# A change to a kernel

A Trainium2 kernel in raw Bass. Each change is traced through the code before it is run; then its result is given, and at the end why.

## The kernel

This version passes the check below. Parts that the changes do not touch are left out, as marked.

~~~python
import concourse.bass as bass
from concourse import mybir
from contextlib import ExitStack
def gnn_moe_block(nc, x, src, dst, eps, g_w1, g_b1, g_w2, g_b2, gamma, beta,
                  wg, bg, e_w1, e_b1, e_w2, e_b2, out):
    fp32 = mybir.dt.float32
    i32 = mybir.dt.int32
    ALU = mybir.AluOpType
    ACT = mybir.ActivationFunctionType
    AX = mybir.AxisListType
    N, D = x.shape
    E = src.shape[0]
    NE, _, H = e_w1.shape
    GH = g_w1.shape[1]
    P = 128
    K = D // P
    GM = GH // P
    EM = H // P
    T = -(-N // P)
    NP = T * P
    LAST = N - (T - 1) * P
    CH = 4
    GE = CH * P
    G = -(-E // GE)
    GFULL = E // GE
    GREST = E - GFULL * GE
    W = 64
    SLOTS = 8
    BANKS = 4
    assert G % SLOTS == 0 and G <= P and GREST > 0
    FAR = 8192.0
    PIECE = 5
    NPIECE = T // PIECE
    MC = 256
    MG = -(-N // MC)
    AC = MG * MC
    MLAST = N - (MG - 1) * MC
    IT = G // SLOTS
    assert NP + W <= AC
    RT = 256
    RH = RT // P
    CAP = (-(-N // RT) + 1) * RT
    ROW = D + 4
    META = D
    BIG = 1.0e6
    BN_EPS = 1e-5
    WOPS = 7
    xn_dram = nc.dram_tensor("xn_dram", [NP, D], fp32, kind="Internal").ap()
    slots_dram = nc.dram_tensor("slots_dram", [NE * CAP, ROW], fp32, kind="Internal").ap()
    y_dram = nc.dram_tensor("y_dram", [2 * NP, D], fp32, kind="Internal").ap()
    ctx = ExitStack()
    with ctx:
        def sb(name, shape, dt=fp32):
            return ctx.enter_context(nc.sbuf_tensor(name, shape, dt))
        def sem(name):
            return ctx.enter_context(nc.semaphore(name))
        x_sb = sb("x_sb", [P, T, D])
        xn = sb("xn", [P, T, ROW])
        agg = sb("agg", [P, K, AC])
        ident = sb("ident", [P, P])
        ones = sb("ones", [P, P])
        upper = sb("upper", [P, P])
# ... lines 63 to 85 left out
        ahead = sb("ahead", [P, G])
        tab_mlp = sb("tab_mlp", [P, IT + 2], i32)
# ... lines 88 to 95 left out
        gw1 = xn_flat[:, 0:K * GH].rearrange("p (k h) -> p k h", h=GH)
        gw2 = xn_flat[:, K * GH:K * GH + GM * D].rearrange("p (m d) -> p m d", d=D)
        hid = xn_flat[:, K * GH + GM * D:K * GH + GM * D + GM * MC].rearrange("p (m c) -> p m c", c=MC)
# ... lines 99 to 102 left out
        NB = NE * EM + GM + 3 * K
# ... lines 104 to 107 left out
        bgb = sb("bgb", [P, NE])
# ... lines 109 to 111 left out
        lg = sb("lg", [P, T, NE])
        lg2 = sb("lg2", [P, T, NE])
        eqs = sb("eqs", [P, T, NE])
        m1 = sb("m1", [P, T, NE])
        m2 = sb("m2", [P, T, NE])
        msum = sb("msum", [P, T, NE])
        tot = sb("tot", [P, T, NE])
        incl = sb("incl", [P, T, NE])
        posn = sb("posn", [P, T, NE])
        v1 = sb("v1", [P, T])
        v2 = sb("v2", [P, T])
        r1 = sb("r1", [P, T])
        r2 = sb("r2", [P, T])
        ex = sb("ex", [P, T])
        w1v = sb("w1v", [P, T])
        w2v = sb("w2v", [P, T])
        valid = sb("valid", [P, T])
        novalid = sb("novalid", [P, T])
        posf = sb("posf", [P, 2, T])
        posi = sb("posi", [P, 2, T], i32)
        rank_e = sb("rank_e", [P, NE])
        eoff = sb("eoff", [P, NE])
        tok = sb("tok", [P, T])
# ... lines 135 to 137 left out
        tab_tile = sb("tab_tile", [P, NE + 1], i32)
# ... lines 139 to 154 left out
        ps = [ctx.enter_context(nc.psum_tensor(f"ps{b}", [P, 512], fp32)) for b in range(8)]
# ... lines 156 to 159 left out
        pads_set, x_pad_set, consts, pool_seq, dve_seq, act_seq = (
            sem(n) for n in ("pads_set", "x_pad_set", "consts", "pool_seq", "dve_seq", "act_seq"))
        dst_ready, src_ready, lists_T, table_ready, bias_T, bias_ready = (
            sem(n) for n in ("dst_ready", "src_ready", "lists_T", "table_ready", "bias_T", "bias_ready"))
        mv_ready, rstd_ready, xn_ready, xn_T, agg_set = (
            sem(n) for n in ("mv_ready", "rstd_ready", "xn_ready", "xn_T", "agg_set"))
        slot_free, idx_ready, near_ready, onehot_ready, win_mm, win_done = (
            sem(n) for n in ("slot_free", "idx_ready", "near_ready", "onehot_ready", "win_mm", "win_done"))
        rows_in = [sem(f"rows_in{s}") for s in range(SLOTS)]
        mm1_done, relu_done, mm2_done, h_done, bn_ready, bn_var, bn_rstd = (
            sem(n) for n in ("mm1_done", "relu_done", "mm2_done", "h_done", "bn_ready", "bn_var", "bn_rstd"))
        bn_applied, h_T, res_done, mv2_ready, rstd2_ready, xn2_ready, xn2_T, xT_ready, gate_done = (
            sem(n) for n in ("bn_applied", "h_T", "res_done", "mv2_ready", "rstd2_ready", "xn2_ready", "xn2_T",
                             "xT_ready", "gate_done"))
        diff_ready, exp_ready, mask_ready, rank_mm, route_ready, slots_in, pads_in = (
            sem(n) for n in ("diff_ready", "exp_ready", "mask_ready", "rank_mm", "route_ready", "slots_in", "pads_in"))
        xs_in, xs_T, xsT_ready, meta_ready, e_mm1, gelu_done, e_mm2, expert_done, wsel_ready, y_ready, ybuf_free = (
            sem(n) for n in ("xs_in", "xs_T", "xsT_ready", "meta_ready", "e_mm1", "gelu_done", "e_mm2",
                             "expert_done", "wsel_ready", "y_ready", "ybuf_free"))
        pe_waited = sem("pe_waited")
        pool_waited, shift_ready = sem("pool_waited"), sem("shift_ready")
        y_out, y_seq, bn_chunks = sem("y_out"), sem("y_seq"), sem("bn_chunks")
        y_in = [sem(f"y_in{q}") for q in range(NPIECE)]
        out_ready, out_stored = sem("out_ready"), sem("out_stored")
        block = ctx.enter_context(nc.Block())
        def rows_of(t0, t1):
            return slice(t0 * P, t1 * P)
        def piece_io(eng, sems, load, t0, t1, dram, tile):
            full = min(t1, T - 1)
            a, b = tile[:, t0:full, 0:D], dram[rows_of(t0, full), :].rearrange("(t p) d -> p t d", p=P)
            eng.dma_start(*((a, b) if load else (b, a))).then_inc(sems, 16)
            if t1 == T:
                a, b = tile[0:LAST, T - 1, 0:D], dram[(T - 1) * P:N, :]
                eng.dma_start(*((a, b) if load else (b, a))).then_inc(sems, 16)
        def table(eng, tab, i, lo, hi):
            return eng.value_load(tab[0:1, bass.ds(i, 1)], min_val=lo, max_val=hi)
        MAXSTEP = G * (NP // W + 1) + 1
        MAXTILE = NE * (-(-N // RT)) + 1
        def window(first, step, first_step, most):
            return nc.s_assert_within(first + (step - first_step) * W, 0, most,
                                      skip_runtime_bounds_check_because="a window starts at or before the last node")
        def extra_steps(eng, s0, s1, body):
            with eng.If(s1 > s0 + 1):
                with eng.Fori(s0 + 1, s1) as s:
                    body(s)
            eng.nop()
        def y_pair(t0, t1):
            second = agg[:, :, :].rearrange("p k n -> p (k n)")[:, 0:T * D].rearrange("p (t d) -> p t d", d=D)
            return xn[:, t0:t1, 0:D], second[:, t0:t1, :]
        def copy_xT(act, t):
            act.wait_ge(xn2_T, t + 1)
            if t >= 2:
                act.wait_ge(gate_done, t - 1)
            act.activation(xT[t % 2][:, :, :], ps[4 + t % 2][:, 0:K * P].rearrange("p (k c) -> p k c", c=P), ACT.Copy)\
               .then_inc(xT_ready, 1)
        def complete_columns(eng, i, body):
            n0 = table(eng, tab_mlp, IT + 1 - i, 0, MG)
            n1 = table(eng, tab_mlp, IT - i, 0, MG)
            with eng.If(n1 > n0):
                with eng.Fori(n0, n1) as n:
                    body(n)
            eng.nop()
        def remaining_columns(eng, body):
            n0 = table(eng, tab_mlp, 1, 0, MG)
            with eng.If(n0 < MG - 1):
                with eng.Fori(n0, MG - 1) as n:
                    body(n)
            eng.nop()
# ... lines 228 to 291 left out
        def _(pool):
# ... lines 293 to 317 left out
            pool.iota(tok[:, :], pattern=[[P, T]], base=0, channel_multiplier=1,
                      allow_small_or_imprecise_dtypes=True).then_inc(consts, 1)
            pool.memset(padrow[:, :, :], 0.0).then_inc(consts, 1)
            pool.wait_ge(consts, 11)
            pool.memset(padrow[:, :, META + 3:META + 4], BIG).then_inc(consts, 1)
            def row_scales(t0, t1, ready, count, done):
                pool.wait_ge(ready, count)
                pool.tensor_scalar(veps[:, t0:t1], mv[:, t0:t1, 1], BN_EPS, None, ALU.add).then_inc(pool_seq, 1)
                pool.tensor_scalar(nmean[:, t0:t1], mv[:, t0:t1, 0], -1.0, None, ALU.mult).then_inc(pool_seq, 1)
                pool.wait_ge(pool_seq, seq[0] + 2)
                pool.tensor_tensor(rstd[:, t0:t1], veps[:, t0:t1], halves[:, t0:t1], ALU.pow).then_inc(pool_seq, 1)
                seq[0] += 3
                pool.wait_ge(pool_seq, seq[0])
                pool.tensor_tensor(nbias[:, t0:t1], nmean[:, t0:t1], rstd[:, t0:t1], ALU.mult).then_inc(done, 1)
            seq = [5]
            for q in range(NPIECE):
                row_scales(q * PIECE, (q + 1) * PIECE, mv_ready, (q + 1) * PIECE, rstd_ready)
            pool.wait_ge(xn_stored, 16 * NPIECE)
            with pool.Fori(0, G // SLOTS) as i:
                for s in range(SLOTS):
                    pool.wait_ge(idx_ready, i * SLOTS + s + 1)
                    pool.sem_inc(pool_waited, 1)
                    for c in range(CH):
                        pool.indirect_dma_start(out=rows[s][:, c, :], out_offset=None, in_=xn_dram[:, :],
                                                in_offset=bass.IndirectOffsetOnAxis(ap=idx[s][:, c:c + 1], axis=0))\
                            .then_inc(rows_in[s], 16)
            pool.wait_ge(bn_var, K)
            pool.tensor_scalar(bnsh[:, :], bnmv[:, :, 1], BN_EPS, None, ALU.add).then_inc(pool_seq, 1)
            seq[0] += 1
            pool.wait_ge(pool_seq, seq[0])
            pool.tensor_tensor(bnsc[:, :], bnsh[:, :], halves[:, 0:K], ALU.pow).then_inc(bn_rstd, 1)
            for q in range(NPIECE):
                row_scales(q * PIECE, (q + 1) * PIECE, mv2_ready, (q + 1) * PIECE, rstd2_ready)
            pool.wait_ge(route_ready, 1)
            for t in range(T):
                for k in range(2):
                    pool.indirect_dma_start(out=slots_dram[:, :], in_=xn[:, t, :], in_offset=None,
                                            out_offset=bass.IndirectOffsetOnAxis(ap=posi[:, k, t:t + 1], axis=0),
                                            bounds_check=NE * CAP - 1, oob_is_err=False).then_inc(slots_in, 16)
            pool.sem_inc(ybuf_free, 1)
            for e in range(NE):
                j0 = table(pool, tab_tile, e, 1, MAXTILE)
                j1 = table(pool, tab_tile, e + 1, 1, MAXTILE)
                with pool.Fori(j0, j1) as j:
                    pool.wait_ge(y_ready, j)
                    pool.sem_inc(pool_waited, 1)
                    for a in range(RH):
                        pool.indirect_dma_start(out=y_dram[:, :], in_=ysb[:, a, :], in_offset=None,
                                                out_offset=bass.IndirectOffsetOnAxis(ap=desti[:, a:a + 1], axis=0),
                                                bounds_check=2 * NP - 1, oob_is_err=False).then_inc(y_out, 16)
                    pool.wait_ge(y_out, j * (16 * RH))
                    pool.sem_inc(ybuf_free, 1)
        @block.scalar
        def _(act):
            for b in range(2):
                act.dma_start(w1s[b][:, :, :], e_w1[b].rearrange("(k p) h -> p k h", p=P)).then_inc(l_w[b], 16)
                act.dma_start(w2s[b][:, :, :], e_w2[b].rearrange("(m p) d -> p m d", p=P)).then_inc(l_w[b], 16)
            act.dma_start(epsb[:, :], eps.rearrange("(a e) -> a e", a=1).broadcast_to((P, 1))).then_inc(l_small, 16)
            def normalise(t, ready, done):
                act.activation(xn[:, t, 0:D], x_sb[:, t, :], ACT.Identity,
                               bias=nbias[:, t:t + 1], scale=rstd[:, t:t + 1]).then_inc(done, 1)
# ... lines 379 to 384 left out
            with act.Fori(0, G // SLOTS) as i:
                for s in range(SLOTS):
                    g = i * SLOTS + s
                    s0 = table(act, tab_step, g, 1, MAXSTEP)
                    s1 = table(act, tab_step, g + 1, 1, MAXSTEP)
                    act.wait_ge(slot_free, g + 1)
                    act.activation(idx[s][:, :], srcT[:, bass.ds(g * CH, CH)], ACT.Copy).then_inc(idx_ready, 1)
                    def one_hot(step, shifts):
                        for c in range(CH):
                            act.activation(onehot[s][:, c, :], iota_w[:, :], ACT.Abs, bias=shifts(c)).then_inc(near_ready, 1)
                        act.wait_ge(near_ready, step * CH)
                        act.activation(onehot[s][:, :, :], onehot[s][:, :, :], ACT.Relu, scale=-1.0, bias=1.0)\
                           .then_inc(onehot_ready, 1)
                    def extra(step):
                        act.wait_ge(win_done, step)
                        k = nc.s_assert_within(step - s0, 0, NP // W - 1,
                                               skip_runtime_bounds_check_because="a span has at most NP / W windows")
                        act.activation(near_k[:, :], below[:, bass.ds(g * CH, CH)], ACT.Identity,
                                       bias=win_off[:, bass.ds(k, 1)]).then_inc(shift_ready, 1)
                        act.wait_ge(shift_ready, step)
                        one_hot(step, lambda c: near_k[:, c:c + 1])
# ... lines 406 to 411 left out
                    cols = slice(q * PIECE * P, (q + 1) * PIECE * P)
                    act.activation(agg[:, k, cols], agg[:, k, cols], ACT.Identity,
                                   bias=bnsh[:, k:k + 1], scale=bnsc[:, k:k + 1]).then_inc(bn_applied, 1)
            for q in range(NPIECE):
                act.wait_ge(rstd2_ready, q + 1)
                if q == 0:
                    act.wait_ge(xn_T, T)
                for t in range(q * PIECE, (q + 1) * PIECE):
                    normalise(t, rstd2_ready, xn2_ready)
                    if t >= 2:
                        copy_xT(act, t - 2)
            for t in range(T - 2, T):
                copy_xT(act, t)
            act.wait_ge(diff_ready, 1)
            act.activation(ex[:, :], v2[:, :], ACT.Exp).then_inc(exp_ready, 1)
            act.wait_ge(route_ready, 1)
            act.sem_inc(gelu_done, EM)
            for e in range(NE):
# ... lines 430 to 443 left out
        def _(dve):
            chain = [0]
            def link(ins):
                chain[0] += 1
                ins.then_inc(dve_seq, 1)
                dve.wait_ge(dve_seq, chain[0])
            dve.memset(x_sb[:, T - 1, :], 0.0).then_inc(x_pad_set, 1)
            dve.memset(agg[:, :, NP:AC], 0.0).then_inc(agg_set, 1)
            dve.wait_ge(l_edges, 64)
            dve.wait_ge(consts, 1)
            dve.tensor_copy(src_f[:, :], src_i[:, :]).then_inc(src_ready, 1)
            link(dve.tensor_copy(dst_f[:, :], dst_i[:, :]))
            dve.tensor_reduce(dminmax[:, 0:1], dst_f[:, :], AX.X, ALU.min).then_inc(dst_ready, 1)
            link(dve.scalar_tensor_tensor(out=dst_real[:, :], in0=dst_f[:, :], scalar=float(NP), in1=dst_f[:, :],
                                          op0=ALU.is_lt, op1=ALU.mult))
# ... lines 459 to 462 left out
            def row_stats(q, done):
                for t in range(q * PIECE, (q + 1) * PIECE):
                    ins = dve.bn_stats(stats[:, t, :], x_sb[:, t, :])
                link(ins)
                for t in range(q * PIECE, (q + 1) * PIECE):
                    dve.bn_aggr(mv[:, t, :], stats[:, t, :]).then_inc(done, 1)
            def set_agg(t):
                dve.wait_ge(xn_T, t + 1)
                dve.tensor_scalar(agg[:, :, t * P:(t + 1) * P],
                                  ps[4 + t % 4][:, 0:K * P].rearrange("p (k c) -> p k c", c=P),
                                  self_w[:, 0:1], None, ALU.mult).then_inc(agg_set, 1)
            dve.wait_ge(l_small, 16 * 8)
            self_w = epsb
            link(dve.tensor_scalar_add(epsb[:, :], epsb[:, :], 1.0))
            for q in range(NPIECE):
                dve.wait_ge(l_x[q], 32 if q == NPIECE - 1 else 16)
                row_stats(q, mv_ready)
            dve.wait_ge(lists_T, 3)
# ... lines 481 to 495 left out
            link(dve.tensor_copy(tab_step[:, 1:G + 1], rem[:, :]))
            link(dve.tensor_copy(tab_win[:, :], wmin[:, :]))
            link(dve.tensor_tensor_scan(ahead[:, :], ones[:, 0:G], ps[2][:, 256:256 + G], float(NP), ALU.mult, ALU.min))
            link(dve.tensor_copy(tab_mlp[:, 1:IT + 1], ahead[:, :].rearrange("p (i s) -> p i s", s=SLOTS)[:, :, SLOTS - 1]))
            link(dve.tensor_scalar(tab_mlp[:, 1:IT + 1], tab_mlp[:, 1:IT + 1], MC.bit_length() - 1, None,
                                   ALU.arith_shift_right))
            link(dve.memset(tab_mlp[:, 0:1], MG))
# ... lines 503 to 512 left out
            dve.sem_inc(relu_done, GM)
            dve.sem_inc(h_done, K)
            def mlp_out(n, real):
                for m in range(GM):
                    if m % 2 == 0:
                        dve.wait_ge(mm1_done, n * (GM // 2) + m // 2 + 1)
                    dve.tensor_scalar(hid[:, m, :], ps[4 + m // 2][:, m % 2 * MC:(m % 2 + 1) * MC],
                                      bcol[:, B_G1 + m:B_G1 + m + 1], 0.0, ALU.add, ALU.max).then_inc(relu_done, 1)
                dve.wait_ge(mm2_done, n + 1)
                for k in range(K):
                    dve.tensor_scalar(agg[:, k, bass.ds(n * MC, MC)], ps[6][:, k * MC:(k + 1) * MC],
                                      bcol[:, B_G2 + k:B_G2 + k + 1], None, ALU.add).then_inc(h_done, 1)
                for k in range(K):
                    dve.wait_ge(h_done, n * K + K + k + 1)
                    dve.bn_stats(bnst[:, k, bass.ds(n, 1), :].rearrange("p a b -> p (a b)"),
                                 agg[:, k, bass.ds(n * MC, real)]).then_inc(bn_chunks, 1)
            with dve.Fori(0, IT) as i:
                complete_columns(dve, i, lambda n: mlp_out(n, MC))
                for s in range(SLOTS):
                    g = i * SLOTS + s
                    s0 = table(dve, tab_step, g, 1, MAXSTEP)
                    s1 = table(dve, tab_step, g + 1, 1, MAXSTEP)
                    w0 = table(dve, tab_win, g, 0, NP - 1)
                    def add(step):
                        cols = bass.ds(window(w0, step, s0, NP), W)
                        dve.wait_ge(win_mm, step)
                        dve.wait_ge(win_done, step)
                        dve.tensor_tensor(agg[:, :, cols], agg[:, :, cols],
                                          ps[s % BANKS][:, 0:K * W].rearrange("p (k w) -> p k w", w=W), ALU.add)\
                           .then_inc(win_done, 1)
# ... lines 543 to 547 left out
            mlp_out(MG - 1, MLAST)
            dve.wait_ge(bn_chunks, K * MG)
            for k in range(K):
                dve.bn_aggr(bnmv[:, k, :], bnst[:, k, :, :].rearrange("p a b -> p (a b)")).then_inc(bn_var, 1)
            dve.wait_ge(bn_rstd, 1)
            link(dve.tensor_tensor(bnsc[:, :], bnsc[:, :], bcol[:, B_GA:B_GA + K], ALU.mult))
            link(dve.tensor_tensor(bnsh[:, :], bnmv[:, :, 0], bnsc[:, :], ALU.mult))
            dve.tensor_tensor(bnsh[:, :], bcol[:, B_BE:B_BE + K], bnsh[:, :], ALU.subtract).then_inc(bn_ready, 1)
            for q in range(NPIECE):
                for t in range(q * PIECE, (q + 1) * PIECE):
                    dve.wait_ge(h_T, t + 1)
                    dve.tensor_tensor(x_sb[:, t, :], x_sb[:, t, :], ps[t % 4][:, 0:D], ALU.add).then_inc(res_done, 1)
                dve.wait_ge(res_done, (q + 1) * PIECE)
                row_stats(q, mv2_ready)
            dve.wait_ge(gate_done, T)
            all_e = (P, T, NE)
            rk = rank_e[:, :].unsqueeze(1).broadcast_to(all_e)
            vd = valid[:, :].unsqueeze(2).broadcast_to(all_e)
            link(dve.tensor_tensor(lg[:, :, :], ps[7][:, 0:T * NE].rearrange("p (t e) -> p t e", e=NE),
                                   bgb[:, :].unsqueeze(1).broadcast_to(all_e), ALU.add))
            def choose(logits, v, r, m):
                link(dve.tensor_reduce(v[:, :], logits[:, :, :], AX.X, ALU.max))
                link(dve.tensor_tensor(eqs[:, :, :], logits[:, :, :], v[:, :].unsqueeze(2).broadcast_to(all_e), ALU.is_equal))
                link(dve.tensor_tensor(eqs[:, :, :], eqs[:, :, :], rk, ALU.mult))
                link(dve.tensor_reduce(r[:, :], eqs[:, :, :], AX.X, ALU.max))
                link(dve.tensor_tensor(m[:, :, :], rk, r[:, :].unsqueeze(2).broadcast_to(all_e), ALU.is_equal))
            choose(lg, v1, r1, m1)
            link(dve.scalar_tensor_tensor(out=lg2[:, :, :], in0=m1[:, :, :], scalar=-3.0e38, in1=lg[:, :, :],
                                          op0=ALU.mult, op1=ALU.add))
            choose(lg2, v2, r2, m2)
            dve.tensor_tensor(v2[:, :], v2[:, :], v1[:, :], ALU.subtract).then_inc(diff_ready, 1)
            link(dve.tensor_tensor(m1[:, :, :], m1[:, :, :], vd, ALU.mult))
            link(dve.tensor_tensor(m2[:, :, :], m2[:, :, :], vd, ALU.mult))
            dve.tensor_tensor(msum[:, :, :], m1[:, :, :], m2[:, :, :], ALU.add).then_inc(mask_ready, 1)
            dve.wait_ge(exp_ready, 1)
            link(dve.tensor_scalar_add(w1v[:, :], ex[:, :], 1.0))
            link(dve.reciprocal(w1v[:, :], w1v[:, :]))
            link(dve.tensor_tensor(w2v[:, :], ex[:, :], w1v[:, :], ALU.mult))
            link(dve.tensor_copy(xn[:, :, META + 0], w1v[:, :]))
            link(dve.tensor_copy(xn[:, :, META + 1], w2v[:, :]))
            link(dve.tensor_scalar(xn[:, :, META + 2], r1[:, :], -1.0, float(NE), ALU.mult, ALU.add))
            link(dve.tensor_copy(xn[:, :, META + 3], tok[:, :]))
            dve.wait_ge(rank_mm, 2)
            link(dve.tensor_copy(tot[:, :, :], ps[6][:, 256:256 + T * NE].rearrange("p (t e) -> p t e", e=NE)))
            for e in range(NE):
                last = dve.tensor_tensor_scan(incl[:, :, e], ones[:, 0:T], tot[:, :, e], 0.0, ALU.mult, ALU.add)
            link(last)
            link(dve.tensor_tensor(posn[:, :, :], incl[:, :, :], tot[:, :, :], ALU.subtract))
            link(dve.tensor_tensor(posn[:, :, :], posn[:, :, :],
                                   ps[6][:, 0:T * NE].rearrange("p (t e) -> p t e", e=NE), ALU.add))
            link(dve.tensor_tensor(posn[:, :, :], posn[:, :, :], eoff[:, :].unsqueeze(1).broadcast_to(all_e), ALU.add))
            link(dve.tensor_scalar(novalid[:, :], valid[:, :], -BIG, BIG, ALU.mult, ALU.add))
            for k, m in ((0, m1), (1, m2)):
                link(dve.tensor_tensor(eqs[:, :, :], m[:, :, :], posn[:, :, :], ALU.mult))
                link(dve.tensor_reduce(posf[:, k, :], eqs[:, :, :], AX.X, ALU.add))
                link(dve.tensor_tensor(posf[:, k, :], posf[:, k, :], novalid[:, :], ALU.add))
            link(dve.tensor_copy(posi[:, :, :], posf[:, :, :]))
            link(dve.tensor_copy(cnt[:, :], incl[:, T - 1, :]))
            link(dve.tensor_tensor(padf[:, :], cnt[:, :], eoff[:, :], ALU.add))
            link(dve.tensor_copy(tab_pad[:, :], padf[:, :]))
# ... lines 608 to 616 left out
            def take_tile(j, jm):
                dve.wait_ge(xs_T, jm + 1)
                dve.tensor_copy(xsT[:, :, :].rearrange("p k c -> p (k c)"), ps[4][:, :]).then_inc(xsT_ready, 1)
                dve.wait_ge(ybuf_free, j)
                dve.tensor_copy(meta[:, bass.ds(jm % 2, 1), :].rearrange("p o (a c) -> p (o a) c", c=4),
                                xs[:, :, META:META + 4]).then_inc(meta_ready, 1)
            dve.wait_ge(l_gw, 48)
            dve.sem_inc(y_seq, RH)
            dve.sem_inc(wsel_ready, WOPS)
            take_tile(1, 1)
            for e in range(NE):
                j0 = table(dve, tab_tile, e, 1, MAXTILE)
                j1 = table(dve, tab_tile, e + 1, 1, MAXTILE)
                with dve.Fori(j0, j1) as j:
# ... lines 631 to 633 left out
                    dve.wait_ge(meta_ready, j + 1)
                    dve.tensor_scalar(is1[:, :], mt[:, :, 2], float(e), None, ALU.is_equal).then_inc(wsel_ready, 1)
                    dve.wait_ge(wsel_ready, base + 1)
                    dve.tensor_scalar(not1[:, :], is1[:, :], -1.0, 1.0, ALU.mult, ALU.add).then_inc(wsel_ready, 1)
# ... lines 638 to 653 left out
            for q in range(NPIECE):
                t0, t1 = q * PIECE, (q + 1) * PIECE
                dve.wait_ge(y_in[q], 64 if q == NPIECE - 1 else 32)
                for y in y_pair(t0, t1):
                    link(dve.tensor_tensor(x_sb[:, t0:t1, :], x_sb[:, t0:t1, :], y, ALU.add))
                dve.sem_inc(out_ready, 1)
        @block.tensor
        def _(pe):
# ... lines 662 to 665 left out
            for b, lst in ((0, dst_f), (1, src_f)):
                for c in range(CH):
                    ins = pe.transpose(ps[b][:, c * G:(c + 1) * G], lst[:, c * P:(c + 1) * P], ident[0:G, 0:G])
                ins.then_inc(lists_T, 1)
            for k in range(2):
                ins = pe.matmul(ps[2][:, k * P:k * P + G], dspread[:, k, :], ident[0:G, 0:G], start=True, stop=True)
            ins.then_inc(lists_T, 1)
            pe.wait_ge(l_small, 16 * 8)
            pe.transpose(ps[3][:, 0:NB], brows[:, :], ident[0:NB, 0:NB]).then_inc(bias_T, 1)
            def transpose_rows(t, bank, done):
                for k in range(K):
                    ins = pe.transpose(ps[bank][:, k * P:(k + 1) * P], xn[:, t, k * P:(k + 1) * P], ident[:, :])
                ins.then_inc(done, 1)
            for t in range(T):
                pe.wait_ge(xn_ready, t + 1)
                if t >= 4:
                    pe.wait_ge(agg_set, t - 2)
                transpose_rows(t, 4 + t % 4, xn_T)
            def mlp(n):
                for m in range(GM):
                    if m % 2 == 0:
                        pe.wait_ge(relu_done, n * GM + m + 2)
                    for k in range(K):
                        ins = pe.matmul(ps[4 + m // 2][:, m % 2 * MC:(m % 2 + 1) * MC], gw1[:, k, m * P:(m + 1) * P],
                                        agg[:, k, bass.ds(n * MC, MC)], start=(k == 0), stop=(k == K - 1))
                    if m % 2 == 1:
                        ins.then_inc(mm1_done, 1)
                pe.wait_ge(h_done, n * K + K)
                for k in range(K):
                    for m in range(GM):
                        if k == 0:
                            pe.wait_ge(relu_done, n * GM + GM + m + 1)
                        ins = pe.matmul(ps[6][:, k * MC:(k + 1) * MC], gw2[:, m, k * P:(k + 1) * P], hid[:, m, :],
                                        start=(m == 0), stop=(m == GM - 1))
                ins.then_inc(mm2_done, 1)
            pe.wait_ge(table_ready, 1)
            pe.wait_ge(l_gw, 48)
            with pe.Fori(0, IT) as i:
                pe.wait_ge(slot_free, i * SLOTS + SLOTS)
                pe.sem_inc(pe_waited, 1)
                complete_columns(pe, i, mlp)
                for s in range(SLOTS):
                    g = i * SLOTS + s
                    s0 = table(pe, tab_step, g, 1, MAXSTEP)
                    s1 = table(pe, tab_step, g + 1, 1, MAXSTEP)
                    def product(step):
                        pe.wait_ge(onehot_ready, step)
                        for k in range(K):
                            for c in range(CH):
                                ins = pe.matmul(ps[s % BANKS][:, k * W:(k + 1) * W], rows[s][:, c, k * P:(k + 1) * P],
                                                onehot[s][:, c, :], start=(c == 0), stop=(c == CH - 1))
                        ins.then_inc(win_mm, 1)
                    pe.wait_ge(slot_free, g + SLOTS - BANKS + 1)
                    pe.wait_ge(rows_in[s], (i + 1) * (16 * CH))
                    product(s0)
                    extra_steps(pe, s0, s1, product)
            pe.wait_ge(slot_free, SLOTS + G)
            remaining_columns(pe, mlp)
            mlp(MG - 1)
            def gate(t):
                pe.wait_ge(xT_ready, t + 1)
                for k in range(K):
                    ins = pe.matmul(ps[7][:, t * NE:(t + 1) * NE], xT[t % 2][:, k, :], wgs[:, k, :],
                                    start=(k == 0), stop=(k == K - 1))
                ins.then_inc(gate_done, 1)
            for q in range(NPIECE):
                pe.wait_ge(bn_applied, (q + 1) * K)
                for t in range(q * PIECE, (q + 1) * PIECE):
                    if t >= 4:
                        pe.wait_ge(res_done, t - 3)
                    for k in range(K):
                        ins = pe.transpose(ps[t % 4][:, k * P:(k + 1) * P], agg[:, k, t * P:(t + 1) * P], ident[:, :])
                    ins.then_inc(h_T, 1)
            for t in range(T):
                pe.wait_ge(xn2_ready, t + 1)
                if t >= 2:
                    pe.wait_ge(xT_ready, t - 1)
                transpose_rows(t, 4 + t % 2, xn2_T)
                if t >= 1:
                    gate(t - 1)
            gate(T - 1)
            pe.wait_ge(mask_ready, 1)
            pe.matmul(ps[6][:, 0:T * NE], upper[:, :], msum[:, :, :].rearrange("p t e -> p (t e)"),
                      start=True, stop=True).then_inc(rank_mm, 1)
            pe.matmul(ps[6][:, 256:256 + T * NE], ones[:, :], msum[:, :, :].rearrange("p t e -> p (t e)"),
                      start=True, stop=True).then_inc(rank_mm, 1)
            def transpose_tile(jm):
                pe.wait_ge(xs_in, jm * 16)
                for a in range(RH):
                    for k in range(K):
                        ins = pe.transpose(ps[4][:, k * RT + a * P:k * RT + (a + 1) * P],
                                           xs[:, a, k * P:(k + 1) * P], ident[:, :])
                ins.then_inc(xs_T, 1)
            pe.wait_ge(route_ready, 1)
            pe.sem_inc(xs_T, 1)
            pe.sem_inc(e_mm1, EM)
            pe.sem_inc(e_mm2, 1)
            transpose_tile(1)
            for e in range(NE):
# ... lines 765 to 768 left out
                with pe.Fori(j0, j1) as j:
                    pe.wait_ge(xsT_ready, j)
                    for m in range(EM):
                        if m >= 4:
                            pe.wait_ge(gelu_done, j * EM + m - 3)
                        for k in range(K):
                            ins = pe.matmul(ps[m % 4][:, 0:RT], w1s[b][:, k, m * P:(m + 1) * P], xsT[:, k, :],
                                            start=(k == 0), stop=(k == K - 1))
                        ins.then_inc(e_mm1, 1)
                    transpose_tile(j + 1)
                    pe.wait_ge(y_seq, j * RH)
# ... lines 780 to 787 left out
_INS = ['x', 'src', 'dst', 'L0_gnn_eps', 'L0_gnn_W1', 'L0_gnn_b1', 'L0_gnn_W2', 'L0_gnn_b2', 'L0_gnn_gamma',
        'L0_gnn_beta', 'L0_ffn_Wg', 'L0_ffn_bg', 'L0_ffn_W1', 'L0_ffn_b1', 'L0_ffn_W2', 'L0_ffn_b2']
def kernel(**inputs):
# ... lines 791 to 796 left out
    for name in _INS:
        a = np.ascontiguousarray(inputs[name])
        arrays[f"in_{name}"] = a
        args.append(nc.dram_tensor(f"in_{name}", a.shape, mybir.dt.from_np(a.dtype), kind="ExternalInput").ap())
    x = inputs['x']
    args.append(nc.dram_tensor("out_x", x.shape, mybir.dt.from_np(np.dtype('float32')), kind="ExternalOutput").ap())
# ... lines 803 to 806 left out
~~~

## The check

Each version is built for the chip and then run in the instruction-level simulator with its race detector on. The run must end, and the outputs must be finite and agree with the reference within bounds. A version can fail by a data race, a semaphore race, a deadlock, NaN or inf, wrong values, a read of memory that it has not written, or a refusal by the build. The simulator fills memory that was never written with NaN and refuses most reads of bytes that still belong to an earlier tile.

## Change 1, to the kernel above

~~~diff
--- before.py
+++ after.py
@@ -31,12 +31,12 @@
     FAR = 8192.0
     PIECE = 5
     NPIECE = T // PIECE
-    MC = 256
-    MG = -(-N // MC)
-    AC = MG * MC
+    MC = 128
+    MG = NP // MC
+    AC = NP + W
     MLAST = N - (MG - 1) * MC
-    IT = G // SLOTS
-    assert NP + W <= AC
+    CK = 4
+    IT = G // CK
     RT = 256
     RH = RT // P
     CAP = (-(-N // RT) + 1) * RT
@@ -176,7 +176,7 @@
         xs_in, xs_T, xsT_ready, meta_ready, e_mm1, gelu_done, e_mm2, expert_done, wsel_ready, y_ready, ybuf_free = (
             sem(n) for n in ("xs_in", "xs_T", "xsT_ready", "meta_ready", "e_mm1", "gelu_done", "e_mm2",
                              "expert_done", "wsel_ready", "y_ready", "ybuf_free"))
-        pe_waited = sem("pe_waited")
+        pe_waited, piece_routed = sem("pe_waited"), sem("piece_routed")
         pool_waited, shift_ready = sem("pool_waited"), sem("shift_ready")
         y_out, y_seq, bn_chunks = sem("y_out"), sem("y_seq"), sem("bn_chunks")
         y_in = [sem(f"y_in{q}") for q in range(NPIECE)]
@@ -346,14 +346,18 @@
             seq[0] += 1
             pool.wait_ge(pool_seq, seq[0])
             pool.tensor_tensor(bnsc[:, :], bnsh[:, :], halves[:, 0:K], ALU.pow).then_inc(bn_rstd, 1)
-            for q in range(NPIECE):
-                row_scales(q * PIECE, (q + 1) * PIECE, mv2_ready, (q + 1) * PIECE, rstd2_ready)
-            pool.wait_ge(route_ready, 1)
-            for t in range(T):
-                for k in range(2):
-                    pool.indirect_dma_start(out=slots_dram[:, :], in_=xn[:, t, :], in_offset=None,
-                                            out_offset=bass.IndirectOffsetOnAxis(ap=posi[:, k, t:t + 1], axis=0),
-                                            bounds_check=NE * CAP - 1, oob_is_err=False).then_inc(slots_in, 16)
+            def scatter(q):
+                pool.wait_ge(piece_routed, q + 1)
+                for t in range(q * PIECE, (q + 1) * PIECE):
+                    for k in range(2):
+                        pool.indirect_dma_start(out=slots_dram[:, :], in_=xn[:, t, :], in_offset=None,
+                                                out_offset=bass.IndirectOffsetOnAxis(ap=posi[:, k, t:t + 1], axis=0),
+                                                bounds_check=NE * CAP - 1, oob_is_err=False).then_inc(slots_in, 16)
+            for q in range(NPIECE + 1):
+                if q < NPIECE:
+                    row_scales(q * PIECE, (q + 1) * PIECE, mv2_ready, (q + 1) * PIECE, rstd2_ready)
+                if q >= 1:
+                    scatter(q - 1)
             pool.sem_inc(ybuf_free, 1)
             for e in range(NE):
                 j0 = table(pool, tab_tile, e, 1, MAXTILE)
@@ -412,18 +416,18 @@
                     cols = slice(q * PIECE * P, (q + 1) * PIECE * P)
                     act.activation(agg[:, k, cols], agg[:, k, cols], ACT.Identity,
                                    bias=bnsh[:, k:k + 1], scale=bnsc[:, k:k + 1]).then_inc(bn_applied, 1)
-            for q in range(NPIECE):
-                act.wait_ge(rstd2_ready, q + 1)
-                if q == 0:
-                    act.wait_ge(xn_T, T)
-                for t in range(q * PIECE, (q + 1) * PIECE):
-                    normalise(t, rstd2_ready, xn2_ready)
-                    if t >= 2:
-                        copy_xT(act, t - 2)
-            for t in range(T - 2, T):
-                copy_xT(act, t)
-            act.wait_ge(diff_ready, 1)
-            act.activation(ex[:, :], v2[:, :], ACT.Exp).then_inc(exp_ready, 1)
+            act.wait_ge(xn_T, T)
+            for q in range(NPIECE + 1):
+                if q < NPIECE:
+                    act.wait_ge(rstd2_ready, q + 1)
+                    for t in range(q * PIECE, (q + 1) * PIECE):
+                        normalise(t, rstd2_ready, xn2_ready)
+                if q >= 1:
+                    for t in range((q - 1) * PIECE, q * PIECE):
+                        copy_xT(act, t)
+                    act.wait_ge(diff_ready, q)
+                    piece = slice((q - 1) * PIECE, q * PIECE)
+                    act.activation(ex[:, piece], v2[:, piece], ACT.Exp).then_inc(exp_ready, 1)
             act.wait_ge(route_ready, 1)
             act.sem_inc(gelu_done, EM)
             for e in range(NE):
@@ -496,7 +500,7 @@
             link(dve.tensor_copy(tab_step[:, 1:G + 1], rem[:, :]))
             link(dve.tensor_copy(tab_win[:, :], wmin[:, :]))
             link(dve.tensor_tensor_scan(ahead[:, :], ones[:, 0:G], ps[2][:, 256:256 + G], float(NP), ALU.mult, ALU.min))
-            link(dve.tensor_copy(tab_mlp[:, 1:IT + 1], ahead[:, :].rearrange("p (i s) -> p i s", s=SLOTS)[:, :, SLOTS - 1]))
+            link(dve.tensor_copy(tab_mlp[:, 1:IT + 1], ahead[:, :].rearrange("p (i s) -> p i s", s=CK)[:, :, CK - 1]))
             link(dve.tensor_scalar(tab_mlp[:, 1:IT + 1], tab_mlp[:, 1:IT + 1], MC.bit_length() - 1, None,
                                    ALU.arith_shift_right))
             link(dve.memset(tab_mlp[:, 0:1], MG))
@@ -513,10 +517,9 @@
             dve.sem_inc(relu_done, GM)
             dve.sem_inc(h_done, K)
             def mlp_out(n, real):
+                dve.wait_ge(mm1_done, n + 1)
                 for m in range(GM):
-                    if m % 2 == 0:
-                        dve.wait_ge(mm1_done, n * (GM // 2) + m // 2 + 1)
-                    dve.tensor_scalar(hid[:, m, :], ps[4 + m // 2][:, m % 2 * MC:(m % 2 + 1) * MC],
+                    dve.tensor_scalar(hid[:, m, :], ps[4][:, m * MC:(m + 1) * MC],
                                       bcol[:, B_G1 + m:B_G1 + m + 1], 0.0, ALU.add, ALU.max).then_inc(relu_done, 1)
                 dve.wait_ge(mm2_done, n + 1)
                 for k in range(K):
@@ -526,9 +529,10 @@
                     dve.wait_ge(h_done, n * K + K + k + 1)
                     dve.bn_stats(bnst[:, k, bass.ds(n, 1), :].rearrange("p a b -> p (a b)"),
                                  agg[:, k, bass.ds(n * MC, real)]).then_inc(bn_chunks, 1)
-            with dve.Fori(0, IT) as i:
-                complete_columns(dve, i, lambda n: mlp_out(n, MC))
+            with dve.Fori(0, G // SLOTS) as i:
                 for s in range(SLOTS):
+                    if s % CK == 0:
+                        complete_columns(dve, i * (SLOTS // CK) + s // CK, lambda n: mlp_out(n, MC))
                     g = i * SLOTS + s
                     s0 = table(dve, tab_step, g, 1, MAXSTEP)
                     s1 = table(dve, tab_step, g + 1, 1, MAXSTEP)
@@ -553,55 +557,69 @@
             link(dve.tensor_tensor(bnsc[:, :], bnsc[:, :], bcol[:, B_GA:B_GA + K], ALU.mult))
             link(dve.tensor_tensor(bnsh[:, :], bnmv[:, :, 0], bnsc[:, :], ALU.mult))
             dve.tensor_tensor(bnsh[:, :], bcol[:, B_BE:B_BE + K], bnsh[:, :], ALU.subtract).then_inc(bn_ready, 1)
-            for q in range(NPIECE):
+            def residual(q):
                 for t in range(q * PIECE, (q + 1) * PIECE):
                     dve.wait_ge(h_T, t + 1)
                     dve.tensor_tensor(x_sb[:, t, :], x_sb[:, t, :], ps[t % 4][:, 0:D], ALU.add).then_inc(res_done, 1)
                 dve.wait_ge(res_done, (q + 1) * PIECE)
                 row_stats(q, mv2_ready)
-            dve.wait_ge(gate_done, T)
-            all_e = (P, T, NE)
-            rk = rank_e[:, :].unsqueeze(1).broadcast_to(all_e)
-            vd = valid[:, :].unsqueeze(2).broadcast_to(all_e)
-            link(dve.tensor_tensor(lg[:, :, :], ps[7][:, 0:T * NE].rearrange("p (t e) -> p t e", e=NE),
-                                   bgb[:, :].unsqueeze(1).broadcast_to(all_e), ALU.add))
-            def choose(logits, v, r, m):
-                link(dve.tensor_reduce(v[:, :], logits[:, :, :], AX.X, ALU.max))
-                link(dve.tensor_tensor(eqs[:, :, :], logits[:, :, :], v[:, :].unsqueeze(2).broadcast_to(all_e), ALU.is_equal))
-                link(dve.tensor_tensor(eqs[:, :, :], eqs[:, :, :], rk, ALU.mult))
-                link(dve.tensor_reduce(r[:, :], eqs[:, :, :], AX.X, ALU.max))
-                link(dve.tensor_tensor(m[:, :, :], rk, r[:, :].unsqueeze(2).broadcast_to(all_e), ALU.is_equal))
-            choose(lg, v1, r1, m1)
-            link(dve.scalar_tensor_tensor(out=lg2[:, :, :], in0=m1[:, :, :], scalar=-3.0e38, in1=lg[:, :, :],
-                                          op0=ALU.mult, op1=ALU.add))
-            choose(lg2, v2, r2, m2)
-            dve.tensor_tensor(v2[:, :], v2[:, :], v1[:, :], ALU.subtract).then_inc(diff_ready, 1)
-            link(dve.tensor_tensor(m1[:, :, :], m1[:, :, :], vd, ALU.mult))
-            link(dve.tensor_tensor(m2[:, :, :], m2[:, :, :], vd, ALU.mult))
-            dve.tensor_tensor(msum[:, :, :], m1[:, :, :], m2[:, :, :], ALU.add).then_inc(mask_ready, 1)
-            dve.wait_ge(exp_ready, 1)
-            link(dve.tensor_scalar_add(w1v[:, :], ex[:, :], 1.0))
-            link(dve.reciprocal(w1v[:, :], w1v[:, :]))
-            link(dve.tensor_tensor(w2v[:, :], ex[:, :], w1v[:, :], ALU.mult))
-            link(dve.tensor_copy(xn[:, :, META + 0], w1v[:, :]))
-            link(dve.tensor_copy(xn[:, :, META + 1], w2v[:, :]))
-            link(dve.tensor_scalar(xn[:, :, META + 2], r1[:, :], -1.0, float(NE), ALU.mult, ALU.add))
-            link(dve.tensor_copy(xn[:, :, META + 3], tok[:, :]))
-            dve.wait_ge(rank_mm, 2)
-            link(dve.tensor_copy(tot[:, :, :], ps[6][:, 256:256 + T * NE].rearrange("p (t e) -> p t e", e=NE)))
-            for e in range(NE):
-                last = dve.tensor_tensor_scan(incl[:, :, e], ones[:, 0:T], tot[:, :, e], 0.0, ALU.mult, ALU.add)
-            link(last)
-            link(dve.tensor_tensor(posn[:, :, :], incl[:, :, :], tot[:, :, :], ALU.subtract))
-            link(dve.tensor_tensor(posn[:, :, :], posn[:, :, :],
-                                   ps[6][:, 0:T * NE].rearrange("p (t e) -> p t e", e=NE), ALU.add))
-            link(dve.tensor_tensor(posn[:, :, :], posn[:, :, :], eoff[:, :].unsqueeze(1).broadcast_to(all_e), ALU.add))
-            link(dve.tensor_scalar(novalid[:, :], valid[:, :], -BIG, BIG, ALU.mult, ALU.add))
-            for k, m in ((0, m1), (1, m2)):
-                link(dve.tensor_tensor(eqs[:, :, :], m[:, :, :], posn[:, :, :], ALU.mult))
-                link(dve.tensor_reduce(posf[:, k, :], eqs[:, :, :], AX.X, ALU.add))
-                link(dve.tensor_tensor(posf[:, k, :], posf[:, k, :], novalid[:, :], ALU.add))
-            link(dve.tensor_copy(posi[:, :, :], posf[:, :, :]))
+            PE8 = (P, PIECE, NE)
+            rk = rank_e[:, :].unsqueeze(1).broadcast_to(PE8)
+            def route(q):
+                t0, t1 = q * PIECE, (q + 1) * PIECE
+                vd = valid[:, t0:t1].unsqueeze(2).broadcast_to(PE8)
+                dve.wait_ge(gate_done, t1)
+                link(dve.tensor_tensor(lg[:, t0:t1, :], ps[7][:, t0 * NE:t1 * NE].rearrange("p (t e) -> p t e", e=NE),
+                                       bgb[:, :].unsqueeze(1).broadcast_to(PE8), ALU.add))
+                def choose(logits, v, r, m):
+                    link(dve.tensor_reduce(v[:, t0:t1], logits[:, t0:t1, :], AX.X, ALU.max))
+                    link(dve.tensor_tensor(eqs[:, t0:t1, :], logits[:, t0:t1, :],
+                                           v[:, t0:t1].unsqueeze(2).broadcast_to(PE8), ALU.is_equal))
+                    link(dve.tensor_tensor(eqs[:, t0:t1, :], eqs[:, t0:t1, :], rk, ALU.mult))
+                    link(dve.tensor_reduce(r[:, t0:t1], eqs[:, t0:t1, :], AX.X, ALU.max))
+                    link(dve.tensor_tensor(m[:, t0:t1, :], rk, r[:, t0:t1].unsqueeze(2).broadcast_to(PE8), ALU.is_equal))
+                choose(lg, v1, r1, m1)
+                link(dve.scalar_tensor_tensor(out=lg2[:, t0:t1, :], in0=m1[:, t0:t1, :], scalar=-3.0e38,
+                                              in1=lg[:, t0:t1, :], op0=ALU.mult, op1=ALU.add))
+                choose(lg2, v2, r2, m2)
+                dve.tensor_tensor(v2[:, t0:t1], v2[:, t0:t1], v1[:, t0:t1], ALU.subtract).then_inc(diff_ready, 1)
+                dve.tensor_tensor(m1[:, t0:t1, :], m1[:, t0:t1, :], vd, ALU.mult)
+                link(dve.tensor_tensor(m2[:, t0:t1, :], m2[:, t0:t1, :], vd, ALU.mult))
+                dve.tensor_tensor(msum[:, t0:t1, :], m1[:, t0:t1, :], m2[:, t0:t1, :], ALU.add).then_inc(mask_ready, 1)
+                dve.wait_ge(exp_ready, q + 1)
+                link(dve.tensor_scalar_add(w1v[:, t0:t1], ex[:, t0:t1], 1.0))
+                link(dve.reciprocal(w1v[:, t0:t1], w1v[:, t0:t1]))
+                dve.tensor_copy(xn[:, t0:t1, META + 0], w1v[:, t0:t1])
+                dve.tensor_tensor(xn[:, t0:t1, META + 1], ex[:, t0:t1], w1v[:, t0:t1], ALU.mult)
+                dve.tensor_scalar(xn[:, t0:t1, META + 2], r1[:, t0:t1], -1.0, float(NE), ALU.mult, ALU.add)
+                dve.tensor_copy(xn[:, t0:t1, META + 3], tok[:, t0:t1])
+                dve.wait_ge(rank_mm, 2 * (q + 1))
+                link(dve.tensor_copy(tot[:, t0:t1, :], ps[6][:, 256:256 + PIECE * NE].rearrange("p (t e) -> p t e", e=NE)))
+                for e in range(NE):
+                    so_far = incl[:, t0 - 1, e:e + 1] if q else 0.0
+                    last = dve.tensor_tensor_scan(incl[:, t0:t1, e], ones[:, 0:PIECE], tot[:, t0:t1, e], so_far,
+                                                  ALU.mult, ALU.add)
+                link(last)
+                link(dve.tensor_tensor(posn[:, t0:t1, :], incl[:, t0:t1, :], tot[:, t0:t1, :], ALU.subtract))
+                link(dve.tensor_tensor(posn[:, t0:t1, :], posn[:, t0:t1, :],
+                                       ps[6][:, 0:PIECE * NE].rearrange("p (t e) -> p t e", e=NE), ALU.add))
+                link(dve.tensor_tensor(posn[:, t0:t1, :], posn[:, t0:t1, :],
+                                       eoff[:, :].unsqueeze(1).broadcast_to(PE8), ALU.add))
+                if q == 0:
+                    link(dve.tensor_scalar(novalid[:, :], valid[:, :], -BIG, BIG, ALU.mult, ALU.add))
+                dve.tensor_tensor(eqs[:, t0:t1, :], m1[:, t0:t1, :], posn[:, t0:t1, :], ALU.mult)
+                link(dve.tensor_tensor(lg2[:, t0:t1, :], m2[:, t0:t1, :], posn[:, t0:t1, :], ALU.mult))
+                dve.tensor_reduce(posf[:, 0, t0:t1], eqs[:, t0:t1, :], AX.X, ALU.add)
+                link(dve.tensor_reduce(posf[:, 1, t0:t1], lg2[:, t0:t1, :], AX.X, ALU.add))
+                link(dve.tensor_tensor(posf[:, :, t0:t1], posf[:, :, t0:t1],
+                                       novalid[:, t0:t1].unsqueeze(1).broadcast_to((P, 2, PIECE)), ALU.add))
+                link(dve.tensor_copy(posi[:, :, t0:t1], posf[:, :, t0:t1]))
+                dve.sem_inc(piece_routed, 1)
+            residual(0)
+            for q in range(NPIECE):
+                if q + 1 < NPIECE:
+                    residual(q + 1)
+                route(q)
             link(dve.tensor_copy(cnt[:, :], incl[:, T - 1, :]))
             link(dve.tensor_tensor(padf[:, :], cnt[:, :], eoff[:, :], ALU.add))
             link(dve.tensor_copy(tab_pad[:, :], padf[:, :]))
@@ -682,14 +700,12 @@
                     pe.wait_ge(agg_set, t - 2)
                 transpose_rows(t, 4 + t % 4, xn_T)
             def mlp(n):
+                pe.wait_ge(relu_done, n * GM + GM)
                 for m in range(GM):
-                    if m % 2 == 0:
-                        pe.wait_ge(relu_done, n * GM + m + 2)
                     for k in range(K):
-                        ins = pe.matmul(ps[4 + m // 2][:, m % 2 * MC:(m % 2 + 1) * MC], gw1[:, k, m * P:(m + 1) * P],
+                        ins = pe.matmul(ps[4][:, m * MC:(m + 1) * MC], gw1[:, k, m * P:(m + 1) * P],
                                         agg[:, k, bass.ds(n * MC, MC)], start=(k == 0), stop=(k == K - 1))
-                    if m % 2 == 1:
-                        ins.then_inc(mm1_done, 1)
+                ins.then_inc(mm1_done, 1)
                 pe.wait_ge(h_done, n * K + K)
                 for k in range(K):
                     for m in range(GM):
@@ -700,11 +716,12 @@
                 ins.then_inc(mm2_done, 1)
             pe.wait_ge(table_ready, 1)
             pe.wait_ge(l_gw, 48)
-            with pe.Fori(0, IT) as i:
-                pe.wait_ge(slot_free, i * SLOTS + SLOTS)
-                pe.sem_inc(pe_waited, 1)
-                complete_columns(pe, i, mlp)
+            with pe.Fori(0, G // SLOTS) as i:
                 for s in range(SLOTS):
+                    if s % CK == 0:
+                        pe.wait_ge(slot_free, i * SLOTS + s + SLOTS)
+                        pe.sem_inc(pe_waited, 1)
+                        complete_columns(pe, i * (SLOTS // CK) + s // CK, mlp)
                     g = i * SLOTS + s
                     s0 = table(pe, tab_step, g, 1, MAXSTEP)
                     s1 = table(pe, tab_step, g + 1, 1, MAXSTEP)
@@ -728,7 +745,7 @@
                     ins = pe.matmul(ps[7][:, t * NE:(t + 1) * NE], xT[t % 2][:, k, :], wgs[:, k, :],
                                     start=(k == 0), stop=(k == K - 1))
                 ins.then_inc(gate_done, 1)
-            for q in range(NPIECE):
+            def transpose_h(q):
                 pe.wait_ge(bn_applied, (q + 1) * K)
                 for t in range(q * PIECE, (q + 1) * PIECE):
                     if t >= 4:
@@ -736,19 +753,26 @@
                     for k in range(K):
                         ins = pe.transpose(ps[t % 4][:, k * P:(k + 1) * P], agg[:, k, t * P:(t + 1) * P], ident[:, :])
                     ins.then_inc(h_T, 1)
-            for t in range(T):
-                pe.wait_ge(xn2_ready, t + 1)
-                if t >= 2:
-                    pe.wait_ge(xT_ready, t - 1)
-                transpose_rows(t, 4 + t % 2, xn2_T)
-                if t >= 1:
-                    gate(t - 1)
-            gate(T - 1)
-            pe.wait_ge(mask_ready, 1)
-            pe.matmul(ps[6][:, 0:T * NE], upper[:, :], msum[:, :, :].rearrange("p t e -> p (t e)"),
-                      start=True, stop=True).then_inc(rank_mm, 1)
-            pe.matmul(ps[6][:, 256:256 + T * NE], ones[:, :], msum[:, :, :].rearrange("p t e -> p (t e)"),
-                      start=True, stop=True).then_inc(rank_mm, 1)
+            def gate_piece(q):
+                for t in range(q * PIECE, (q + 1) * PIECE):
+                    pe.wait_ge(xn2_ready, t + 1)
+                    if t >= 2:
+                        pe.wait_ge(xT_ready, t - 1)
+                    transpose_rows(t, 4 + t % 2, xn2_T)
+                    if t > q * PIECE:
+                        gate(t - 1)
+                gate((q + 1) * PIECE - 1)
+            def rank_piece(q):
+                pe.wait_ge(mask_ready, q + 1)
+                m = msum[:, q * PIECE:(q + 1) * PIECE, :].rearrange("p t e -> p (t e)")
+                pe.matmul(ps[6][:, 0:PIECE * NE], upper[:, :], m, start=True, stop=True).then_inc(rank_mm, 1)
+                pe.matmul(ps[6][:, 256:256 + PIECE * NE], ones[:, :], m, start=True, stop=True).then_inc(rank_mm, 1)
+            transpose_h(0)
+            for q in range(NPIECE):
+                if q + 1 < NPIECE:
+                    transpose_h(q + 1)
+                gate_piece(q)
+                rank_piece(q)
             def transpose_tile(jm):
                 pe.wait_ge(xs_in, jm * 16)
                 for a in range(RH):
~~~

### Trace

1. Hunks in order.
- Constants: MC 256→128, MG = NP//MC, AC = NP+W, CK = 4, IT = G//CK. These touch agg, hid, tab_mlp and bnst.
- New semaphore piece_routed.
- Pool: the scatter goes per piece, behind piece_routed, interleaved with row_scales.
- ACT: normalise(q), copy_xT of piece q-1 and Exp per piece; touches xn2_ready, xT_ready, diff_ready, exp_ready.
- DVE tab_mlp: stride CK.
- DVE mlp_out: ps[4] holds all GM blocks; one mm1_done per chunk.
- DVE edge loop: complete_columns every 4 slots.
- DVE residual(q)/route(q): per-piece routing; ps[7], ps[6]; several links dropped.
- PE mlp: ps[4], one relu_done wait, one mm1_done.
- PE edge loop: slot_free wait every 4 slots.
- PE transpose_h/gate_piece/rank_piece interleaved.

2. Shapes. The inputs are not printed. `ps[4][:, :]` copied into xsT of K*RT columns gives K = 2, D = 256. The old mlp used banks 4+m//2 below ps[6], so GM ≤ 4, and GM*128 ≤ 512 fits ps[4]. MG = NP/128 = T, and MLAST = N-(T-1)*128 = LAST. agg becomes K*(NP+64). `y_pair` needs T*D = 2*NP, which fits. `window(..., NP)` reaches NP+W = AC, exactly the edge. `dve.memset(agg[:, :, NP:AC], 0.0)` covers 64 columns.

3. mlp semaphores. relu_done starts at GM. PE chunk n waits for `n*GM+GM`, that is, all relu reads of chunk n-1 in ps[4]. DVE waits for `mm1_done >= n+1`, raised on the last matmul of all GM groups; the Trainium skill, "TensorE: Matmul & The Clock Gate", states that matmuls complete in program order. The groups in ps[4] are sequential, each closed before the next start=True, so clearing the bits loses no sum. The relu overwrite of hid for chunk n comes after DVE's `wait_ge(mm2_done, n)` of the chunk before. These counts agree.

4. complete_columns. The index i*2 + s//4 runs 0..IT-1. Call 0 reads tab_mlp[IT+1] and tab_mlp[IT]; call IT-1 reads entries 2 and 1; remaining_columns starts at entry 1. PE and DVE use the same index. At i=0, s=4, PE waits `slot_free >= 12`, against the final `SLOTS + G`, so 12 means groups 0..3 are added. The increments of slot_free are in left-out lines. The printed counts are consistent.

5. Deadlock in the routing pipeline? Streams:
- DVE: residual(0), residual(1), route(0), residual(2), route(1)…
- PE: transpose_h(0), transpose_h(1), gate_piece(0), rank_piece(0), transpose_h(2), gate_piece(1)…
- ACT: normalise(0); normalise(1), copy(0), exp(0); normalise(2), copy(1), exp(1)…
- Pool: rs(0); rs(1), scatter(0); rs(2), scatter(1)…

transpose_h(1), t=5..9, waits `res_done >= t-3` = 2..6, supplied by residual(0) and residual(1). rs(1) needs mv2_ready 10 from residual(1), so normalise(1) runs, then copy(0) feeds gate_piece(0). route(0) needs gate_done 5, raises diff_ready 1, ACT gives exp_ready 1, mask_ready 1 lets rank_piece(0) give rank_mm 2, and piece_routed 1 releases scatter(0). Next, transpose_h(2) for t=14 waits res_done 11 from residual(2), which follows route(0), already free. normalise(2) needs rs(2), after scatter(0) is issued and residual(2) is done. copy(1) follows, then gate_piece(1) completes. On the last trip q = NPIECE, ACT does only copy and exp with `diff_ready >= NPIECE`, and Pool only scatter(NPIECE-1). No cycle.

6. ps[6]: can rank_piece(1) overwrite columns that route(0) still reads? It waits `mask_ready >= 2`, raised in route(1), after the linked reads of `ps[6][:, 256:...]` and `ps[6][:, 0:PIECE*NE]` in route(0). Ordered. ps[7]: route(0) reads columns 0..5·NE in a linked add; gate(5) writes the same bank after rank_piece(0), whose `mask_ready >= 1` follows that add. The bank is clear of a collision.

7. ps[4]/ps[5] and xT. transpose_rows(t) waits `xT_ready >= t-1`, the copy of t-2 from the same bank. copy_xT(t) waits `gate_done >= t-1` before overwriting xT[t%2]. For t=5: gate(3) must be done, and it is. These match as before.

8. The xn rows. scatter(q) reads xn[:, t, :]. Columns 0:D come from normalise, ordered through xn2_ready, gate_done and route(q). The four META writes carry no semaphore, but the linked tot copy follows them on the DVE queue, and piece_routed follows the linked posi copy. The other unlinked writes (m1, eqs, posf[:,0]) are each followed by a linked op before a reader. lg2 reuse comes after the linked choose. `incl[:, t0-1, e:e+1]` was written by route(q-1) under `link(last)`. novalid is written at q=0 before its read.

9. The v2 subtraction. Old lines: `dve.tensor_tensor(v2, v2, v1, subtract).then_inc(diff_ready, 1)`, then linked m1. New: the m1 product is unlinked, followed by linked m2, then the msum read of m1 and m2. It is closed by the m2 link. The last link of choose(lg2) precedes the m2 rewrite.

10. Removed waits. The old scatter stood behind `pool.wait_ge(route_ready, 1)`; now only piece_routed. Writes to slots_dram of pad rows (pads_in, tab_pad, padrow) lie in left-out lines. Printed: padf = cnt + eoff, so pads start past the real rows of each expert, and scatter positions are eoff + rank below cnt. The ranges are disjoint. Invalid rows get BIG and are dropped by bounds_check. `tok`, `eoff`, `rank_e` readiness on DVE is unchanged by the move, as DVE still waits for `bn_rstd` ahead of the routing, and Pool raises it after `pool.wait_ge(consts, 11)`. ACT keeps `wait_ge(xn_T, T)` ahead of the first normalise.

11. sem_inc on piece_routed. It is a sequencer instruction; the Trainium skill, "PSUM — Partial Sum Buffer", warns that such an increment is no completion signal. Here it follows `dve.wait_ge(dve_seq, chain[0])` of the posi link, so the copy has completed. It has a single incrementer, in order. diff_ready, mask_ready, exp_ready and rank_mm also have one source each.

12. The exp read. ACT reads v2[piece] after `diff_ready >= q`; DVE reads ex after `exp_ready >= q+1` in route(q), raised at ACT trip q+1. The counts agree: route(0) ↔ diff 1 ↔ exp 1. ex and v2 slices are disjoint between pieces.

13. Values. The running scan seeded from the previous piece's last column reproduces the full scan. w2 = ex·w1v is written straight into META+1. A pointer seed for the scan is a [P,1] SBUF operand starting at partition 0, like its other inputs. SBUF change is small: agg shrinks or stays, tab_mlp and bnst grow by about 160 words together.

14. Forecast. No certain fault was found. The riskiest new access is the scatter reading xn META columns written by unlinked ops, closed by the later `link(dve.tensor_copy(posi...))` before `dve.sem_inc(piece_routed, 1)`. Second come the unlinked m1, eqs and posf writes, each covered by the next link. The remaining risk is a race report in those places or in left-out lines. The version is expected to pass.

Verdict before the run: it passes the check (chance of passing: 62 in 100).

### Result

The version failed with a data race.

~~~text
RaceCondition: Single-core race (core 0)
READ(tab_tile) without proper synchronization with prior op WRITE(tab_tile) which is DVE instruction #695, but this READ is only synchronized with DVE instructions through #689.
Prior Instruction I-4157 : DVE TensorScalarPtr wait:S[dve_seq]>=160 out=[dt.int32@tab_tile_set:[[9, 128], [1, 8]]] in=[dt.int32@tab_tile_set:[[9, 128], [1, 8]], 8] op0=AluOpType.arith_shift_right reverse0=False op1=AluOpType.bypass reverse1=False apply_transpose=False is_tensor_scalar_addr=False is_scalar_tensor_tensor=False is_tensor_tensor_scan=False negate_second_output=False  update:S[dve_seq]++1
Current Instruction I-936 :  PL TensorLoad out=[R[Pool_tmp_load_tab_tile_935]] in=[dt.int32@tab_tile_set:[[9, 1], [1, 1]]] 
~~~

## Trying a fix

The message names Pool's load of `tab_tile` into a register, I-936. The unfinished writer is DVE #695, I-4157, an `arith_shift_right` over `[1, 8]` of `tab_tile` behind `dve_seq>=160`; Pool is ordered only through DVE #689. The load is `table(pool, tab_tile, e, 1, MAXTILE)`, after the scatter. The shift is in left-out lines, likely after the `cnt` copy that follows the last `route(q)`. The last DVE signal Pool waits for is `piece_routed`, raised after the `posi` copy and before `cnt`. The change deleted `pool.wait_ge(route_ready, 1)`, which had also covered the table. A repair must order Pool behind the finished table, after the last scatter, so that pieces still scatter early. ACT and PE keep their printed `route_ready` waits ahead of the expert loop.

~~~diff
--- before.py
+++ after.py
@@ -359,4 +359,5 @@
                 if q >= 1:
                     scatter(q - 1)
+            pool.wait_ge(route_ready, 1)
             pool.sem_inc(ybuf_free, 1)
             for e in range(NE):
~~~

The wait returns the order that the starting kernel had before the table loads, whose DVE side the change leaves alone. It stands after every scatter, and DVE likely raises `route_ready` without needing `ybuf_free`, so no cycle is expected; the threshold stays 1 and no memory is added. The main risk is a left-out reader that relied on `slots_in` to imply the old `route_ready` wait, or a later fault in the expert phase that this race hid. Chance of passing: 77 in 100.

The patched version passed the check.

The run confirms that the race is gone and that the new wait causes no deadlock in the check; the patched version was not run on a chip. The patch cures the fault. Every per-piece scatter stays ahead of the wait, so the change loses no part; only the first `ybuf_free` increment is also held back. The try guessed at left-out lines for the place of the shift and for what raises `route_ready`.

## Why change 1 failed

The deciding rule comes from the Trainium skill, "Trainium Architecture — The Big Picture": engines run in parallel and synchronise only through semaphores. Before the change, one `route_ready` wait on Pool guarded both the scatter and the later table loads. A chip is exposed too: a stale or unshifted `j0` or `j1` would give Pool's `Fori` wrong trip counts (not run).

The trace in hindsight. Step 10 went wrong. It noted "The old scatter stood behind `pool.wait_ge(route_ready, 1)`; now only piece_routed" and then, for Pool's later accesses, tested only slots_dram. It never read further down the Pool stream to `table(pool, tab_tile, e, 1, MAXTILE)`. The printed code gave two signs: ACT and PE both keep a wait on route_ready ahead of their `for e in range(NE)` loops, and DVE computes `cnt` from `incl[:, T - 1, :]` only after the last `dve.sem_inc(piece_routed, 1)`. Step 14's "No certain fault was found" is therefore false.

The counts in steps 3 to 7 and 12 recount correctly. Steps 8 and 9 closed unlinked DVE writes by a later link; the patched version keeps those lines and passes. For DVE's own reads, a semaphore wait or one intervening DVE instruction was measured on trn2 to remove the stale read. The scatter's read of the META columns rests on DVE completing in queue order, which was not run on a chip here.

To carry over. When a coarse wait on an engine is replaced by finer per-piece waits, list every later access on that engine's stream that the old wait ordered, `value_load` table reads included. Check that each is still ordered after the work it depends on, either by an increment of the new semaphore that the engine has waited for by then or by another wait.
